# A change to a kernel

A Trainium2 kernel in raw Bass. Each change is traced through the code before it is run; then its result is given, and at the end why.

## The inputs

From the reference program:

~~~python
kernel_name = 'mk_gnn_preln_d2_gnn_r64_a2e471'
~~~

The reference program's inputs, by name, type and shape:

~~~text
x: float32 [100000, 128]
src: int32 [50000]
dst: int32 [50000]
edge_attr_20: float32 [50000, 20]
edge_weight: float32 [50000]
L0_gnn_W_l: float32 [128, 128]
L0_gnn_b_l: float32 [128]
L0_gnn_W_r: float32 [128, 128]
L0_gnn_b_r: float32 [128]
L0_gnn_att: float32 [4, 32]
L0_gnn_bias: float32 [128]
L1_gnn_W_in2f: float32 [128, 128]
L1_gnn_Wf1: float32 [20, 128]
L1_gnn_bf1: float32 [128]
L1_gnn_Wf2: float32 [128, 128]
L1_gnn_bf2: float32 [128]
L1_gnn_Wo1: float32 [128, 128]
L1_gnn_bo1: float32 [128]
L1_gnn_Wo2: float32 [128, 128]
L1_gnn_bo2: float32 [128]
~~~

## The kernel

This version passes the check below. Parts that the changes do not touch are left out, as marked.

~~~python
from contextlib import ExitStack
import concourse.bass as bass
from concourse import mybir
P = 128
F = 128
HEADS = 4
HC = F // HEADS
TILES = 4
C = TILES * P
J = 16
GROUP = J * P
QUADS = J // 4
J_ACT = J - 2
RX = 4
# ... lines 15 to 18 left out
PRE = 8
EARLY = (1, 1)
DEPTH = 24
GSEM = 4
PACK = 7
PR = 32
LAG = 11
LEAD = 4
# ... lines 27 to 33 stand in the diff
BF16 = mybir.dt.bfloat16
I32 = mybir.dt.int32
def turn(k, u):
    return k + u // 2 + 1
def gnn(nc, x, src, dst, edge_attr, edge_weight, W_l, b_l, W_r, b_r, att, bias,
# ... lines 39 to 42 left out
    NC = -(-E // C)
# ... lines 44 to 49 left out
    x1_dram = nc.dram_tensor("x1_dram", (N, F), F32).ap()
    x1_end_dram = nc.dram_tensor("x1_end_dram", (NC, P, TILES * F), F32).ap()
    sum_dram = nc.dram_tensor("sum_dram", (N + C, F), F32).ap()
# ... lines 53 to 58 stand in the diff
    attr_dram = nc.dram_tensor("attr_dram", (NC * C, RBF), F32).ap()
    stage_dram = nc.dram_tensor("stage_dram", (STAGED, 2, P, TILES * F), F32).ap()
    with ExitStack() as ctx:
        def sb(name, shape, dt=F32):
            return ctx.enter_context(nc.sbuf_tensor(name, shape, dt))
        def two(name, shape, dt=F32):
            return [sb(f"{name}{i}", shape, dt) for i in range(2)]
        def sem(name):
            return ctx.enter_context(nc.semaphore(name))
        def sems(name, n=2):
            return [sem(f"{name}{i}") for i in range(n)]
        bank = [ctx.enter_context(nc.psum_tensor(f"bank{i}", [P, 512], F32)) for i in range(8)]
        wl = sb("wl", [P, F]); wr = sb("wr", [P, F]); wlr = sb("wlr", [P, F])
        win = sb("win", [P, F]); wf1 = sb("wf1", [P, TILES * F]); wf2 = sb("wf2", [P, F])
        wo1 = sb("wo1", [P, F]); wo2 = sb("wo2", [P, F])
        ident = sb("ident", [P, P])
# ... lines 75 to 81 stand in the diff
        cols = sb("cols", [P, 8])
        bo_row = sb("bo_row", [P, TILES * F])
        bias_d3 = sb("bias_d3", [3, 4, F], BF16)
        ones3 = sb("ones3", [3, 512], BF16)
# ... lines 86 to 92 left out
        staged = [DEPTH + (2 * i + 1) * (NC - DEPTH) // (2 * STAGED) for i in range(STAGED)]
        def by_dve(b, what):
            return 20 * b + BY_DVE[what]
# ... lines 96 to 112 left out
        stat_d = stat("stat_d", J, 2)
        stat_e = stat("stat_e", 4 * TILES, 2)
        sidx = [sb(f"sidx{i}", [P, 4], I32) for i in range(2)]
        with ExitStack() as place:
            def at(name, shape, dt=F32):
                return place.enter_context(nc.sbuf_tensor(name, shape, dt))
            turned = [at(f"turned{i}", [P, 512]) for i in range(2)]
# ... lines 120 to 125 stand in the diff
        a_hd = [sb(f"a_hd{i}", [P, C]) for i in range(LAG + 1)]
# ... lines 127 to 132 stand in the diff
        a_xo = [sb(f"a_xo{i}", [P, TILES * F]) for i in range(4)]
        p_keep = two("p_keep", [PR, C + 1], BF16)
        p_last = two("p_last", [PR, C + 1], BF16)
        p_score = sb("p_score", [PR, C])
        p_run = sb("p_run", [PR, C + 1])
        p_tail = sb("p_tail", [PR, C + 1])
# ... lines 139 to 145 stand in the diff
        p_dif = sb("p_dif", [PR, 16])
        p_exp = sb("p_exp", [PR, 16])
        p_den = sb("p_den", [PR, 8])
        p_lse = two("p_lse", [PR, 8])
        with ExitStack() as place:
            def at(name, shape, dt=F32):
                return place.enter_context(nc.sbuf_tensor(name, shape, dt))
# ... lines 153 to 156 left out
            keep_b = at("keep_b", [P, C], BF16)
# ... lines 158 to 165 left out
            part3 = at("part3", [3, 3, 2 * F])
            part3b = at("part3b", [3, 2, 2 * F], BF16)
# ... lines 168 to 174 stand in the diff
            b_x = at2("b_x", [P, TILES * F])
            b_fa = at2("b_fa", [P, TILES * 32])
# ... lines 177 to 200 left out
        with ExitStack() as place:
# ... lines 202 to 204 left out
            f_ssp_out = [at(f"f_ssp_out{i}", [P, 512]) for i in range(QUADS)]
            f_sums = d_n + [at(f"f_sums{i}", [P, J * F]) for i in range(RX - RN)]
# ... lines 207 to 213 stand in the diff
        pool_step = sem("pool_step"); sync_step = sem("sync_step")
        setup = sem("setup")
        weights_ready = sem("weights_ready")
        keep_ready = sem("keep_ready"); index_turned = sem("index_turned")
        index_ready = sem("index_ready"); store_setup = sem("store_setup"); parts = sem("parts")
        xd_loaded = sems("xd_loaded", RX); x1_stored = sems("x1_stored", RN)
# ... lines 220 to 223 left out
        keep_loaded = sems("keep_loaded")
        gathered = sems("gathered", GSEM); stage_gathered = sems("stage_gathered"); stage_stored = sem("stage_stored"); stage_loaded = sem("stage_loaded")
        cleared = sem("cleared"); early_scattered = sems("early_scattered"); end_stored = sems("end_stored")
# ... lines 227 to 231 left out
        self_mm = sem("self_mm"); v_mm = sem("v_mm")
        self_relu = sem("self_relu"); v_copied = sem("v_copied"); edge_max = sem("edge_max")
# ... lines 234 to 240 stand in the diff
        b_src_ld = sems("b_src_ld"); sidx_ld = sems("sidx_ld"); b_col_ld = sems("b_col_ld")
        x1_scattered = sems("x1_scattered"); added = sems("added")
# ... lines 243 to 253 left out
        f_x1_ld = sems("f_x1_ld", RX); f_sum_ld = sems("f_sum_ld", RX); out_stored = sems("out_stored", RN)
        f_turned = sem("f_turned"); f_abs = sem("f_abs")
# ... lines 256 to 274 left out
        def _(sp):
            def const(tile, a, loaded=load_const):
                sp.dma_start(tile, a).then_inc(loaded, 16)
            def load(g, slot):
                for q in range(QUADS):
                    sp.dma_start(d_x[slot][:, q * 512:(q + 1) * 512], node_rows(x, g)[:, q * 512:(q + 1) * 512]).then_inc(xd_loaded[slot], 16)
# ... lines 281 to 304 left out
            for g in range(ROUNDS * RX, NG):
                if g == NG - 1:
                    sp.wait_ge(x1_stored[(g - 1) % RN], 16 * QUADS * in_slot[(g - 1) % RN])
# ... lines 308 to 314 stand in the diff
                if isinstance(k, int) and k == NG - 1:
                    sp.dma_start(sum_flat[k * GROUP * F:(N + C) * F].rearrange("(p m) -> p m", p=P), zero[:, :]).then_inc(cleared, 16)
                else:
                    sp.dma_start(sum_flat[bass.ds(k * GROUP * F, GROUP * F)].rearrange("(p m) -> p m", p=P),
                                 zero[:, 0:J * F]).then_inc(cleared, 16)
            def pack_rows(b):
                s = b % 2
                if b >= 2:
                    sp.wait_ge(rows_dve, by_dve(b - 2, "dec"))
                    sp.sem_inc(sync_step, 1)
                for h in range(HEADS):
                    rows = bass.AP(tensor=keep_dram.tensor, offset=PACK * b * C, ap=[[C, 8], [1, C + 1]])
                    sp.dma_start(p_keep[s][8 * h:8 * h + 8, :], rows).then_inc(pack_loaded[s], 16)
                    sp.dma_start(p_last[s][8 * h:8 * h + 8, :], last_dram[PACK * b:PACK * b + 8, :]).then_inc(pack_loaded[s], 16)
            def step_a(t):
                if t % PACK == 2 and t < NC:
                    pack_rows(t // PACK)
                c = t - LAG + 1
                if 0 <= c < NC:
# ... lines 334 to 340 stand in the diff
                    if c >= 2:
                        sp.wait_ge(end_stored[c % 2], 16 * (c // 2))
                    sp.sem_inc(sync_step, 1)
                    sp.dma_start(x1_end_dram[c:c + 1, :, :].rearrange("o p f -> (o p) f"),
                                 a_xo[c % 4][:, :]).then_inc(end_stored[c % 2], 16)
                if t % 2 and t < NC:
                    clear(t // 2)
                if t + DEPTH - LAG - 2 in staged:
                    g = t + DEPTH - LAG - 2
                    i = staged.index(g)
                    if i:
                        sp.wait_ge(stage_loaded, 32 * i)
                        sp.sem_inc(sync_step, 1)
                    for sent in (weighted, x1_ready):
                        sp.wait_ge(sent, g - DEPTH + 1)
                        sp.sem_inc(sync_step, 1)
                    sp.dma_start(a_xs[g % DEPTH][:, :], stage_dram[i, 0, :, :]).then_inc(stage_loaded, 16)
                    sp.dma_start(a_xd[g % DEPTH][:, :], stage_dram[i, 1, :, :]).then_inc(stage_loaded, 16)
            for i in range(RN):
                sp.wait_ge(x1_stored[i], 16 * QUADS * in_slot[i])
                sp.sem_inc(sync_step, 1)
            sp.wait_ge(stage_stored, 32 * STAGED)
            sp.sem_inc(sync_step, 1)
            sp.dma_start(whole[:, :], whole_dram.rearrange("n o -> o n").broadcast_to([PR, NC])).then_inc(whole_loaded, 16)
# ... lines 365 to 370 left out
            def load_rows_b(k, u, t0):
                s = u % 2
                t = 2 * k + u
                if t0 >= 2:
                    sp.wait_ge(b_y_ready, t - 1)
                    sp.sem_inc(sync_step, 1)
                    sp.wait_ge(b_masked, t - 1)
                    sp.sem_inc(sync_step, 1)
                    sp.wait_ge(b_xo_ready, t - 1)
                    sp.sem_inc(sync_step, 1)
                sp.dma_start(b_x[s][:, :], x1_end_dram[bass.ds(NC - 1 - t, 1), :, :].rearrange("o p f -> (o p) f")).then_inc(b_x_ld[s], 16)
                sp.dma_start(b_end[s][:, :], ends[:, bass.ds(TILES * (NC - 1 - t), TILES)]).then_inc(b_x_ld[s], 16)
                if t0 >= 2:
                    sp.wait_ge(x1_scattered[s], late(s) * turn(k, u - 2))
                    sp.sem_inc(sync_step, 1)
                sp.dma_start(sidx[s][:, :], index[:, bass.ds(12 * (NC - 1 - t) + 8, 4)]).then_inc(sidx_ld[s], 16)
                if t0 >= 2:
                    sp.wait_ge(b_fa_turned, t - 1)
                    sp.sem_inc(sync_step, 1)
                sp.dma_start(b_fa[s][:, :].rearrange("p (j r) -> p j r", j=TILES)[:, :, 0:RBF],
                             attr_dram[bass.ds((NC - 1 - t) * C, C), :].rearrange("(j p) r -> p j r", p=P)).then_inc(b_fa_ld[s], 16)
            def step_b(k, u, t0, ahead=True):
# ... lines 393 to 396 left out
                if t0 >= 2:
                    sp.wait_ge(b_msg_ready, t - 1)
                    sp.sem_inc(sync_step, 1)
                sp.dma_start(b_goes[s][:, :], goes_dram[bass.ds(NC - 1 - t, 1), :].broadcast_to([P, C])).then_inc(b_goes_ld[s], 16)
                sp.dma_start(b_w[s][:, :], weight_dram[bass.ds(NC - 1 - t, 1), :].broadcast_to([P, C])).then_inc(b_w_ld[s], 16)
                if t0 >= 2:
                    sp.wait_ge(b_at_ready, t - 1)
                    sp.sem_inc(sync_step, 1)
                sp.dma_start(b_src[s][:, :], src_dram[bass.ds(NC - 1 - t, 1), :].broadcast_to([P, C])).then_inc(b_src_ld[s], 16)
# ... lines 406 to 418 left out
            def load_x1(g, slot):
                sp.dma_start(d_x[slot][:, :], node_rows(x1_dram, g)).then_inc(f_x1_ld[slot], 16)
# ... lines 421 to 429 left out
            for g in range(PRE):
                sp.dma_start(f_pre[g][:, :], node_rows(x1_dram, g)).then_inc(f_x1_ld[g // BATCH], 16)
# ... lines 432 to 447 left out
        def _(pool):
# ... lines 449 to 455 left out
            pool.affine_select(out=ident[:, :], in_=ident[:, :], compare_op=ALU.not_equal, fill=1.0, base=0,
                               pattern=[[-1, P]], channel_multiplier=1).then_inc(pool_setup, 1)
# ... lines 458 to 473 left out
            pool.memset(wf1[:, :], 0.0)
# ... lines 475 to 483 stand in the diff
            pool.iota(dump_i[:, :], pattern=[[P, TILES]], base=N, channel_multiplier=1).then_inc(pool_setup, 1)
# ... lines 485 to 488 left out
            pool.dma_start(flat[0:E * RBF].rearrange("(a b) -> a b", a=400),
                           edge_attr.rearrange("e r -> (e r)").rearrange("(a b) -> a b", a=400)).then_inc(store_setup, 16)
            pad_rows = (NC * C - E) * RBF // 32
            pool.dma_start(flat[E * RBF:NC * C * RBF].rearrange("(a b) -> a b", b=32), zero[0:pad_rows, 0:32]).then_inc(store_setup, 16)
            pool.wait_ge(load_weight, 16 * (2 + 2 * TILES))
            pool.sem_inc(pool_step, 1)
            pool.dma_start(weight_dram, weight_f[0:NC, :]).then_inc(store_setup, 16)
# ... lines 496 to 507 stand in the diff
                if h == 0:
                    if t >= GSEM:
                        pool.wait_ge(gathered[t % GSEM], landed(t - GSEM))
                        pool.sem_inc(pool_step, 1)
                    if t >= DEPTH:
                        pool.wait_ge(weighted, t - DEPTH + 1)
                        pool.sem_inc(pool_step, 1)
                for j in (2 * h, 2 * h + 1):
                    pool.indirect_dma_start(a_xs[t % DEPTH][:, j * F:(j + 1) * F], None, x, column(t, j)).then_inc(gathered[t % GSEM], 16)
            def gather_dst(t, h):
                if h == 0 and t >= DEPTH:
                    pool.wait_ge(x1_ready, t - DEPTH + 1)
                    pool.sem_inc(pool_step, 1)
                for j in (2 * h, 2 * h + 1):
                    pool.indirect_dma_start(a_xd[t % DEPTH][:, j * F:(j + 1) * F], None, x, column(t, TILES + j)).then_inc(gathered[t % GSEM], 16)
            def early_scatters(t):
                s = t % 2
                pool.wait_ge(x1_ready, t + 1)
                if t >= 2:
                    pool.wait_ge(early_scattered[s], 16 * EARLY[s] * (t // 2))
                pool.sem_inc(pool_step, 1)
# ... lines 529 to 531 left out
            def gather_stage(i, j):
                slot = DEPTH - 1 - i % 2
                if j == 0 and i >= 2:
                    pool.wait_ge(stage_stored, 32 * (i - 1))
                    pool.sem_inc(pool_step, 1)
                for rows, n in ((a_xs, 0), (a_xd, TILES)):
# ... lines 538 to 540 left out
            def store_stage(i):
                pool.wait_ge(stage_gathered[i % 2], 128 * (i // 2 + 1))
                if i >= 1:
                    pool.wait_ge(stage_stored, 32 * i)
                pool.sem_inc(pool_step, 1)
# ... lines 546 to 569 stand in the diff
            pool.wait_ge(cleared, 16 * NG)
            def scatters(k, u):
# ... lines 572 to 574 left out
                pool.sem_inc(pool_step, 1)
# ... lines 576 to 579 left out
            def adds(k, u, first=False):
# ... lines 581 to 585 left out
                pool.sem_inc(pool_step, 1)
                for j in range(TILES):
                    pool.indirect_dma_start(sum_dram, bass.IndirectOffsetOnAxis(ap=b_at[s][:, j:j + 1], axis=0),
                                            b_sum[s][:, j * F:(j + 1) * F], None, compute_op=ALU.add).then_inc(added[s], 16)
# ... lines 590 to 599 left out
        def statistics(dve, st, n, six_done, sumdif_done, sq_done, var_done, at, count):
# ... lines 601 to 608 left out
            dve.tensor_tensor(st["var"][:, 0:n], st["sq"][:, 0:n], st["sq2"][:, 0:n], ALU.add).then_inc(var_done, 1)
# ... lines 610 to 620 left out
        def _(dve):
# ... lines 622 to 626 left out
            def output_bias():
# ... lines 628 to 641 left out
                link(dve.scalar_tensor_tensor(out=sel3[:, 1, :], in0=part3b[:, 1, :], scalar=ident[0:3, 1:2], in1=sel3[:, 0, :],
                                              op0=ALU.mult, op1=ALU.add))
                link(dve.scalar_tensor_tensor(out=sel3[:, 0, :], in0=part3[:, 2, :], scalar=ident[0:3, 2:3], in1=sel3[:, 1, :],
                                              op0=ALU.mult, op1=ALU.add))
                for j in range(4):
                    last = dve.tensor_copy(bias_d3[:, j, :], sel3[:, 0, F:2 * F])
                last.then_inc(parts, 1)
            def edge_lists():
# ... lines 650 to 652 left out
                dve.tensor_tensor(keep_b[:, :], rawf[:, 1, :], rawf[:, 3, :], ALU.is_equal).then_inc(keep_ready, 1)
                dve.tensor_scalar(gather_f[:, :], rawf[:, 1, :], float(N - 1), None, ALU.min)
                link(dve.tensor_tensor(goes_f[:, :], rawf[:, 1, :], rawf[:, 2, :], ALU.is_equal))
# ... lines 656 to 661 stand in the diff
                link(dve.tensor_tensor(whole_f[:, :], last_f[:, 0:1], keep_b[:, 0:1], ALU.mult))
                dve.tensor_scalar(last_b[:, 0:C], last_f[:, :], -1.0, FAR, ALU.add, ALU.mult)
                dve.tensor_scalar(last_b[:, C:C + 1], whole_f[:, :], -FAR, None, ALU.mult).then_inc(keep_ready, 1)
            def edge_weights():
# ... lines 666 to 670 left out
                dve.tensor_tensor(wlr[:, :], wl[:, :], wr[:, :], ALU.add)
                for h in range(HEADS):
                    mine = slice(h * HC, (h + 1) * HC)
                    at = slice(8 * h + PACK - 1, 8 * h + PACK)
                    dve.tensor_scalar(att_relu[mine, at], cols[mine, 0:1], 1.0 - SLOPE, None, ALU.mult)
# ... lines 676 to 688 stand in the diff
                    dve.wait_ge(index_turned, 2 + i)
                    dve.tensor_copy(index[:, :].rearrange("p (c i) -> p c i", i=12)[:, :, 4 * i:4 * i + 4],
# ... lines 691 to 711 left out
            def x1_d(g, slot, m, q):
# ... lines 713 to 715 left out
                dve.tensor_tensor(d_x1[slot % RN][:, q * 512:(q + 1) * 512], bank[6 + q % 2][:, :],
                                  d_x[slot][:, q * 512:(q + 1) * 512], ALU.add).then_inc(d_x1_ready, 1)
# ... lines 718 to 764 left out
            def row(ins, b, n):
                ins.then_inc(rows_dve, 1)
                dve.wait_ge(rows_dve, 20 * b + n)
# ... lines 768 to 780 left out
            def tails(b):
# ... lines 782 to 786 left out
                dve.tensor_scalar(p_col[:, 1:2], p_col[:, 0:1], -1.0, None, ALU.mult).then_inc(rows_dve, 1)
            def tail_sums(b):
                dve.wait_ge(rows_act, by_act(b, "tail"))
                dve.tensor_reduce(p_col[:, 2:3], p_tail[:, :], mybir.AxisListType.X, ALU.add).then_inc(rows_dve, 1)
            def tail_logs(b):
                dve.wait_ge(rows_act, by_act(b, "log"))
                row(dve.tensor_tensor(p_col[:, 4:5], p_col[:, 3:4], p_col[:, 0:1], ALU.add), b, 5)
                dve.tensor_scalar(p_own[:, :], own_col[:, :], p_col[:, 4:5], None, ALU.mult).then_inc(rows_dve, 1)
            def carry_max(b):
# ... lines 796 to 808 left out
                dve.tensor_tensor(p_dif[:, 0:PACK], p_own[:, 0:PACK], p_max[:, 1:PACK + 1], ALU.subtract).then_inc(rows_dve, 1)
            def carry_den(b):
                dve.wait_ge(rows_act, by_act(b, "ratio"))
                row(dve.tensor_tensor(p_own[:, 0:PACK], p_exp[:, 0:PACK], whole[:, PACK * b:PACK * b + PACK], ALU.mult), b, 10)
                dve.tensor_tensor_scan(p_den[:, 0:PACK], p_own[:, 0:PACK], p_exp[:, 8:8 + PACK], 1.0, ALU.mult, ALU.add).then_inc(rows_dve, 1)
            def carry_in(b):
                dve.wait_ge(rows_act, by_act(b, "lse"))
                row(dve.tensor_tensor(p_lse[b % 2][:, 1:PACK + 1], p_den[:, 0:PACK], p_max[:, 1:PACK + 1], ALU.add), b, 12)
                row(dve.tensor_tensor(p_own[:, 0:PACK], p_lse[b % 2][:, 0:PACK], own_col[:, 0:PACK], ALU.mult), b, 13)
                row(dve.tensor_reduce(p_col[:, 5:6], p_own[:, 0:PACK], mybir.AxisListType.X, ALU.add), b, 14)
                row(dve.tensor_tensor(p_run[:, 0:1], p_col[:, 5:6], p_keep[b % 2][:, 0:1], ALU.mult), b, 15)
            def run_max(b):
                row(dve.tensor_tensor_scan(p_run[:, 1:C + 1], p_score[:, :], p_keep[b % 2][:, 1:C + 1], p_run[:, 0:1], ALU.max, ALU.mult), b, 16)
                dve.tensor_tensor(p_q[:, :], p_score[:, :], p_run[:, 0:C], ALU.subtract).then_inc(rows_dve, 1)
            def run_den(b):
                dve.wait_ge(rows_act, by_act(b, "down"))
                dve.scalar_tensor_tensor(out=p_dec[:, :], in0=p_dec[:, :], scalar=1.0, in1=p_keep[b % 2][:, 0:C],
                                         op0=ALU.min, op1=ALU.mult).then_inc(rows_dve, 1)
                dve.wait_ge(rows_act, by_act(b, "decayed"))
                dve.wait_ge(rows_dve, by_dve(b, "dec"))
# ... lines 829 to 837 stand in the diff
                back = 0 <= c < NC
                front = t < NC
                b = t // PACK - 1
                phase = t % PACK
                packed = 0 <= b < NC // PACK
                if front:
                    dve.wait_ge(h_dst, t + 1)
                    dve.wait_ge(turned_src, t + 1)
# ... lines 846 to 865 stand in the diff
                    tail_logs(b)
                if packed and phase == 2:
                    carry_in(b)
                if packed and phase == 3:
                    run_den(b)
                if front:
                    dve.wait_ge(v_copied, t + 1)
                    if t >= 1:
# ... lines 874 to 891 stand in the diff
                if t % 2 == 0 and t + 2 < NC:
                    pair = (t + 2) // 2
                    shifts(dve, stat_e[pair % 2], 4 * TILES, rstd, shift, pair + 1)
                if packed and phase == 0:
# ... lines 896 to 903 stand in the diff
                    statistics(dve, stat_e[t // 2], 4 * TILES, six, sumdif, sq, var, t // 2, t // 2 + 1)
# ... lines 905 to 907 left out
            for t in range(NC + LAG):
# ... lines 909 to 937 left out
            def step_b(k, u, t0, ahead=True, front=True, mid=True, back=True):
# ... lines 939 to 941 left out
                if mid:
                    dve.wait_ge(b_hf, t)
                    dve.wait_ge(b_goes_ld[o], 16 * turn(k, u - 1))
                    dve.tensor_tensor_scan(b_fill[o][:, ::-1], b_goes[o][:, ::-1], bank[3][:, ::-1],
                                           0.0 if t0 == 1 else b_fill[s][:, 0:1], ALU.mult, ALU.add).then_inc(b_fill_ready, 1)
                    dve.wait_ge(b_filter, t)
                    dve.wait_ge(b_w_ld[o], 16 * turn(k, u - 1))
                    dve.scalar_tensor_tensor(out=b_t[:, :], in0=bank[4][:, :], scalar=cols[:, 4:5], in1=b_w[o][:, :],
                                             op0=ALU.add, op1=ALU.mult).then_inc(b_t_ready, 1)
# ... lines 951 to 957 left out
                if front:
                    dve.wait_ge(b_ln_done, t + 1)
                    dve.scalar_tensor_tensor(out=b_s1[:, :], in0=bank[1][:, :], scalar=0.0, in1=b_ln[:, :],
                                             op0=ALU.max, op1=ALU.add).then_inc(b_s1_ready, 1)
# ... lines 962 to 966 left out
                if back:
# ... lines 968 to 973 left out
                    dve.tensor_tensor(b_at[s][:, :], b_dup[:, :], b_col[s][:, 0:TILES], ALU.add).then_inc(b_at_ready, 1)
# ... lines 975 to 1002 left out
            def f_ssp(c, q, c0):
# ... lines 1004 to 1006 left out
                dve.scalar_tensor_tensor(out=f_ssp_out[q][:, :], in0=bank[q][:, :], scalar=cols[:, 6:7],
                                         in1=f_ln_out[q % 2][:, :], op0=ALU.max, op1=ALU.add).then_inc(f_s, 1)
            def f_rows(c, q, slot, m, c0):
# ... lines 1010 to 1015 left out
                elif q == 0:
                    dve.wait_ge(f_x1_ld[slot], 16 * BATCH + 16 * (m + 1 - PRE // RX))
                if q == 0 and c0 >= QUADS * RN:
                    dve.wait_ge(out_stored[slot % RN], 16 * (RX // RN * m + slot // RN))
                dve.tensor_tensor(d_x1[slot % RN][:, q * 512:(q + 1) * 512], bank[4 + q][:, :],
                                  rows[:, q * 512:(q + 1) * 512], ALU.add).then_inc(f_out, 1)
# ... lines 1022 to 1038 left out
        def _(act):
# ... lines 1040 to 1085 left out
            def step_a(t):
                front = t < NC
                ahead = t + 1 < NC
                b = t // PACK - 1
                phase = t % PACK
                packed = 0 <= b < NC // PACK
# ... lines 1092 to 1119 left out
                if packed and phase == 3:
                    act.wait_ge(rows_dve, by_dve(b, "scan"))
                    act.activation(p_run[:, 0:C], p_run[:, 0:C], ACT.Ln, bias=1.0).then_inc(rows_act, 1)
                    act.wait_ge(rows_act, by_act(b, "den_log"))
                    act.activation(p_run[:, 0:C], p_run[:, 0:C], ACT.Exp, scale=-1.0).then_inc(rows_act, 1)
# ... lines 1125 to 1129 left out
                if packed and phase == 1:
                    act.wait_ge(rows_dve, by_dve(b, "dif"))
                    act.activation(p_exp[:, 0:PACK], p_dif[:, 0:PACK], ACT.Exp)
                    act.activation(p_exp[:, 8:8 + PACK], p_dif[:, 8:8 + PACK], ACT.Exp).then_inc(rows_act, 1)
                if packed and phase == 2:
                    act.wait_ge(rows_dve, by_dve(b, "q"))
# ... lines 1136 to 1139 left out
                    act.activation(p_up[:, :], p_q[:, :], ACT.Exp).then_inc(rows_act, 1)
# ... lines 1141 to 1238 left out
        def _(pe):
# ... lines 1240 to 1269 left out
            def d_multiply(g, q):
                c = QUADS * g + q
                to = bank[6 + q % 2]
# ... lines 1273 to 1306 left out
            def step_a(t):
                front = t < NC
                ahead = t + 1 < NC
# ... lines 1310 to 1327 stand in the diff
                    pe.wait_ge(h_dst, t + 1)
                    if t >= 1:
                        pe.wait_ge(edge_max, t)
                    pe.matmul(bank[2][:, :], wlr[:, :], hd[:, :], start=True, stop=True).then_inc(self_mm, 1)
                    pe.wait_ge(differed, t + 1)
                    pe.matmul(bank[3][:, :], wl[:, :], a_dif[:, :], start=True, stop=True).then_inc(v_mm, 1)
                if ahead:
                    turn_src(t + 1)
# ... lines 1336 to 1347 stand in the diff
                    to = bank[5][0:PR, :]
# ... lines 1349 to 1351 left out
                    pe.matmul(to, neg_att_relu[:, mine], a_us[:, :], start=(n == 0), stop=False)
                    pe.wait_ge(v_copied, t + 1)
                    pe.matmul(to, neg_att[:, mine], a_xs[t % DEPTH][:, :], start=False, stop=False)
                    pe.wait_ge(edge_max, t + 1)
# ... lines 1356 to 1361 stand in the diff
                step_a(t)
            def step_b(k, u, t0, front=True, mid=True, back=True):
                s = u % 2
                t = 2 * k + u
                if front:
# ... lines 1367 to 1369 left out
                    pe.transpose(bank[0][:, 0:P], b_fa[s][:, :], ident[:, :]).then_inc(b_fa_turned, 1)
# ... lines 1371 to 1473 left out
~~~

## The check

Each version is built for the chip and then run in the instruction-level simulator with its race detector on. The run must end, and the outputs must be finite and agree with the reference within bounds. A version can fail by a data race, a semaphore race, a deadlock, NaN or inf, wrong values, a read of memory that it has not written, or a refusal by the build. The simulator fills memory that was never written with NaN and refuses most reads of bytes that still belong to an earlier tile.

## Change 1, to the kernel above

~~~diff
--- before.py
+++ after.py
@@ -27,7 +27,8 @@
 FAR = 1e30
 BY_DVE = {"max": 3, "sum": 4, "own": 6, "dif": 9, "den": 11, "q": 17, "dec": 18, "scan": 19, "beta": 20}
 BY_ACT = {"score": 1, "tail": 2, "log": 3, "ratio": 4, "lse": 5, "abs": 6, "down": 7, "decayed": 8, "up": 9, "den_log": 10, "rec": 11}
-STAGED = 10
+STAGED = 16
+FIRST = 20
 ALU = mybir.AluOpType
 ACT = mybir.ActivationFunctionType
 F32 = mybir.dt.float32
@@ -53,6 +54,8 @@
     goes_dram = nc.dram_tensor("goes_dram", (NC, C), BF16).ap()
     src_dram = nc.dram_tensor("src_dram", (NC, C), F32).ap()
     keep_dram = nc.dram_tensor("keep_dram", (NC + 2, C), BF16).ap()
+    beta_dram = nc.dram_tensor("beta_dram", (NC // PACK, PR, C), F32).ap()
+    gate_dram = nc.dram_tensor("gate_dram", (NC, C), BF16).ap()
     last_dram = nc.dram_tensor("last_dram", (NC + 1, C + 1), BF16).ap()
     whole_dram = nc.dram_tensor("whole_dram", (NC, 1), F32).ap()
     weight_dram = nc.dram_tensor("weight_dram", (NC, C), F32).ap()
@@ -75,7 +78,7 @@
         att_relu = sb("att_relu", [P, PR + 8])
         neg_att_relu = sb("neg_att_relu", [P, PR + 8])
         neg_att = sb("neg_att", [P, PR + 8])
-        pick = sb("pick", [PR, PACK * P])
+        neg_ident = sb("neg_ident", [P, P])
         own_col = sb("own_col", [PR, 8])
         same_head = sb("same_head", [PR, PR])
         whole = sb("whole", [PR, NC])
@@ -120,6 +123,7 @@
             d_x = [at(f"d_x{i}", [P, J * F]) for i in range(RX)]
             d_n = [at(f"d_n{i}", [P, J * F]) for i in range(RN)]
             d_x1 = [at(f"d_x1{i}", [P, J * F]) for i in range(RN)]
+            f_beside = at("f_beside", [P, J * F])
         a_ns = sb("a_ns", [P, TILES * F])
         a_nd = sb("a_nd", [P, TILES * F])
         a_dif = sb("a_dif", [P, C])
@@ -127,6 +131,7 @@
         a_us = sb("a_us", [P, C])
         a_u = sb("a_u", [P, C])
         a_keep = two("a_keep", [P, C], BF16)
+        a_beta = two("a_beta", [P, C])
         a_gate = sb("a_gate", [P, C])
         a_pv = sb("a_pv", [P, C])
         a_o = two("a_o", [P, C])
@@ -139,7 +144,7 @@
         p_q = sb("p_q", [PR, C])
         p_dec = sb("p_dec", [PR, C])
         p_up = sb("p_up", [PR, C])
-        p_beta = two("p_beta", [PR, C])
+        p_beta = sb("p_beta", [PR, C])
         p_col = sb("p_col", [PR, 8])
         p_own = sb("p_own", [PR, 8])
         p_max = sb("p_max", [PR, 8])
@@ -168,7 +173,9 @@
             sel3 = at("sel3", [3, 2, 2 * F])
             bo1_all = at("bo1_all", [P, P])
             bo2_all = at("bo2_all", [P, F])
+            pick = at("pick", [PR, PACK * HEADS])
             p_own0 = at("p_own0", [PR, 16])
+            gate_b = at("gate_b", [P, C], BF16)
         with ExitStack() as place:
             def at2(name, shape, dt=F32):
                 return [at(f"{name}{i}", shape, dt) for i in range(2)]
@@ -207,7 +214,7 @@
         a_xs = [sb(f"a_xs{i}", [P, TILES * F]) for i in range(DEPTH)]
         a_xd = [sb(f"a_xd{i}", [P, TILES * F]) for i in range(9)]
         with ExitStack() as place:
-            f_pre = [place.enter_context(nc.sbuf_tensor(f"f_pre{i}", [P, J * F], F32)) for i in range(PRE - RX)] + d_x
+            f_pre = [place.enter_context(nc.sbuf_tensor(f"f_pre{i}", [P, J * F], F32)) for i in range(PRE - RX - 1)] + [f_beside] + d_x
         a_xd += [sb(f"a_xd{i}", [P, TILES * F]) for i in range(len(a_xd), DEPTH)]
         load_first = sem("load_first"); load_const = sem("load_const"); pool_setup = sem("pool_setup")
         load_raw = sem("load_raw"); load_weight = sem("load_weight")
@@ -234,7 +241,7 @@
         score_mm = sem("score_mm")
         whole_loaded = sem("whole_loaded"); pack_loaded = sems("pack_loaded")
         rows_dve = sem("rows_dve"); rows_act = sem("rows_act"); row_mm = sem("row_mm")
-        spread = sem("spread"); based = sem("based")
+        beta_stored = sem("beta_stored"); spread = sems("spread"); based = sem("based")
         weighted = sem("weighted"); sum_scan = sem("sum_scan"); out_turned = sem("out_turned")
         x1_ready = sem("x1_ready")
         b_x_ld = sems("b_x_ld"); b_fa_ld = sems("b_fa_ld"); b_goes_ld = sems("b_goes_ld"); b_w_ld = sems("b_w_ld")
@@ -308,7 +315,7 @@
                 store(g, g % RX)
                 if g + RX < NG:
                     load(g + RX, g % RX)
-            sp.wait_ge(store_setup, 128)
+            sp.wait_ge(store_setup, 144)
             sp.wait_ge(index_ready, 3)
             sum_flat = sum_dram.rearrange("n f -> (n f)")
             def clear(k):
@@ -334,7 +341,16 @@
                     if c >= 2:
                         sp.wait_ge(weighted, c - 1)
                         sp.sem_inc(sync_step, 1)
-                    sp.dma_start(a_keep[c % 2][:, :], keep_dram[c:c + 1, :].broadcast_to([P, C])).then_inc(keep_loaded[c % 2], 16)
+                    if c % PACK == 0:
+                        sp.wait_ge(rows_dve, by_dve(c // PACK, "beta"))
+                        sp.sem_inc(sync_step, 1)
+                        sp.dma_start(beta_dram[c // PACK, :, :], p_beta[:, :]).then_inc(beta_stored, 16)
+                        sp.wait_ge(beta_stored, 16 * (c // PACK + 1))
+                        sp.sem_inc(sync_step, 1)
+                    for h in range(HEADS):
+                        p = 8 * h + c % PACK
+                        sp.dma_start(a_beta[c % 2][h * HC:(h + 1) * HC, :], beta_dram[c // PACK, p:p + 1, :].broadcast_to([HC, C])).then_inc(spread[c % 2], 16)
+                    sp.dma_start(a_keep[c % 2][:, :], gate_dram[c:c + 1, :].broadcast_to([P, C])).then_inc(keep_loaded[c % 2], 16)
                 c = t - LAG - 1
                 if 0 <= c < NC:
                     sp.wait_ge(x1_ready, c + 1)
@@ -475,9 +491,9 @@
             pool.memset(pick[:, :], 0.0)
             pool.memset(zero[:, :], 0.0).then_inc(pool_setup, 1)
             pool.wait_ge(pool_setup, 3)
-            pool.affine_select(out=pick[:, :].rearrange("p (c h k) -> p c h k", c=PACK, h=HEADS),
-                               in_=pick[:, :].rearrange("p (c h k) -> p c h k", c=PACK, h=HEADS), compare_op=ALU.not_equal, fill=-1.0, base=0,
-                               pattern=[[-1, PACK], [-8, HEADS], [0, HC]], channel_multiplier=1)
+            pool.affine_select(out=pick[:, :].rearrange("p (c h) -> p c h", c=PACK),
+                               in_=pick[:, :].rearrange("p (c h) -> p c h", c=PACK), compare_op=ALU.not_equal, fill=1.0, base=0,
+                               pattern=[[-1, PACK], [-8, HEADS]], channel_multiplier=1)
             pool.affine_select(out=lower_f[:, :].rearrange("p (j c) -> p j c", j=TILES),
                                in_=lower_f[:, :].rearrange("p (j c) -> p j c", j=TILES), compare_op=ALU.is_ge, fill=1.0, base=0,
                                pattern=[[0, TILES], [-1, P]], channel_multiplier=1)
@@ -496,12 +512,13 @@
             pool.wait_ge(keep_ready, 5)
             pool.sem_inc(pool_step, 1)
             pool.dma_start(keep_dram, keep_b[0:NC + 2, :]).then_inc(store_setup, 16)
+            pool.dma_start(gate_dram, gate_b[0:NC, :]).then_inc(store_setup, 16)
             pool.dma_start(last_dram, last_b[0:NC + 1, :]).then_inc(store_setup, 16)
             pool.dma_start(whole_dram, whole_f[0:NC, :]).then_inc(store_setup, 16)
             pool.dma_start(goes_dram, goes_b[0:NC, :]).then_inc(store_setup, 16)
             pool.dma_start(src_dram, rawf[0:NC, 0, :]).then_inc(store_setup, 16)
             pool.wait_ge(index_ready, 3)
-            pool.wait_ge(store_setup, 128)
+            pool.wait_ge(store_setup, 144)
             def column(t, n):
                 return bass.IndirectOffsetOnAxis(ap=index[:, 12 * t + n:12 * t + n + 1], axis=0)
             def gather_src(t, h):
@@ -546,24 +563,28 @@
                 for n, rows in enumerate((a_xs, a_xd)):
                     pool.dma_start(stage_dram[i, n, :, :], rows[DEPTH - 1 - i % 2][:, :]).then_inc(stage_stored, 16)
             ahead = [(gather_stage, i, j) for i in range(STAGED) for j in range(TILES)]
-            ahead += [(gather, t, h) for t in range(DEPTH) for gather in (gather_src, gather_dst) for h in range(2)]
+            ahead += [(gather, t, h) for t in range(FIRST) for gather in (gather_src, gather_dst) for h in range(2)]
             for n, (gather, t, h) in enumerate(ahead):
                 done = QUADS * (RX + 1) + n * QUADS * (NG - RX - 3) // len(ahead)
                 pool.wait_ge(d_x1_ready, done)
                 pool.sem_inc(pool_step, 1)
                 if n == TILES * STAGED:
                     store_stage(STAGED - 1)
-                    pool.wait_ge(stage_stored, 32 * STAGED)
-                    pool.sem_inc(pool_step, 1)
                 gather(t, h)
             for i in range(RN):
                 pool.wait_ge(x1_stored[i], 16 * QUADS * in_slot[i])
                 pool.sem_inc(pool_step, 1)
+            pool.wait_ge(stage_stored, 32 * STAGED)
+            pool.sem_inc(pool_step, 1)
+            for t in range(FIRST, DEPTH):
+                for h in range(2):
+                    gather_src(t, h)
+                    gather_dst(t, h)
             rest = [(gather, t, h) for t in range(DEPTH, NC) if t not in staged for gather in (gather_src, gather_dst) for h in range(2)]
             done = 0
             for t in range(NC):
                 early_scatters(t)
-                until = min(len(rest), -(-len(rest) * (t + 1) // (NC - LAG - 8)))
+                until = min(len(rest), -(-len(rest) * (t + 1) // (NC - LAG - 6)))
                 for gather, g, h in rest[done:until]:
                     gather(g, h)
                 done = max(done, until)
@@ -656,6 +677,7 @@
                 dve.scalar_tensor_tensor(out=scatter_f[:, :], in0=goes_f[:, :], scalar=float(SKIP), in1=rawf[:, 1, :],
                                          op0=ALU.mult, op1=ALU.add).then_inc(keep_ready, 1)
                 dve.tensor_copy(goes_b[:, :], goes_f[:, :]).then_inc(keep_ready, 1)
+                dve.tensor_scalar(gate_b[:, :], keep_b[:, :], -1.0, None, ALU.mult)
                 dve.memset(last_f[:, C - 1:C], 1.0)
                 link(dve.tensor_tensor_scan(last_f[:, 0:C - 1][:, ::-1], keep_b[:, 1:C][:, ::-1], keep_b[:, 1:C][:, ::-1], 1.0,
                                             ALU.mult, ALU.mult))
@@ -676,13 +698,14 @@
                     dve.tensor_scalar(neg_att_relu[mine, at], cols[mine, 0:1], SLOPE - 1.0, None, ALU.mult)
                     dve.tensor_scalar(neg_att[mine, at], cols[mine, 0:1], -1.0, None, ALU.mult)
                 dve.wait_ge(pool_setup, 4)
-                parts_of = pick[:, :].rearrange("p (c h k) -> p c h k", c=PACK, h=HEADS)[:, :, :, 0]
+                parts_of = pick[:, :].rearrange("p (c h) -> p c h", c=PACK)
+                dve.tensor_scalar(neg_ident[:, :], ident[:, :], -1.0, None, ALU.mult)
                 dve.memset(own_col[:, :], 0.0)
                 dve.tensor_reduce(p_own0[:, 0:HEADS], parts_of.rearrange("p c h -> p h c"), mybir.AxisListType.X, ALU.add)
                 link(dve.tensor_reduce(p_own0[:, 8:8 + PACK], parts_of, mybir.AxisListType.X, ALU.add))
-                dve.tensor_scalar(own_col[:, 0:PACK], p_own0[:, 8:8 + PACK], -1.0, None, ALU.mult)
+                dve.tensor_copy(own_col[:, 0:PACK], p_own0[:, 8:8 + PACK])
                 for k in range(8):
-                    dve.tensor_scalar(same_head[:, :].rearrange("p (h k) -> p h k", k=8)[:, :, k], p_own0[:, 0:HEADS], -1.0, None, ALU.mult)
+                    dve.tensor_copy(same_head[:, :].rearrange("p (h k) -> p h k", k=8)[:, :, k], p_own0[:, 0:HEADS])
                 dve.tensor_tensor(cols[:, 3:4], cols[:, 1:2], cols[:, 2:3], ALU.add).then_inc(weights_ready, 1)
             def index_columns():
                 for i in range(3):
@@ -829,9 +852,9 @@
                 dve.tensor_tensor_scan(p_run[:, 0:C], p_dec[:, :], p_tail[:, 0:C], 0.0, ALU.mult, ALU.add).then_inc(rows_dve, 1)
             def shares(b):
                 dve.wait_ge(rows_act, by_act(b, "rec"))
-                if b >= 2:
-                    dve.wait_ge(spread, PACK * (b - 1))
-                dve.scalar_tensor_tensor(out=p_beta[b % 2][:, :], in0=p_up[:, :], scalar=1.0, in1=p_run[:, 0:C],
+                if b >= 1:
+                    dve.wait_ge(beta_stored, 16 * b)
+                dve.scalar_tensor_tensor(out=p_beta[:, :], in0=p_up[:, :], scalar=1.0, in1=p_run[:, 0:C],
                                          op0=ALU.min, op1=ALU.mult).then_inc(rows_dve, 1)
             def step_a(t):
                 c = t - LAG
@@ -846,20 +869,6 @@
                     if t >= 1:
                         dve.wait_ge(v_mm, t)
                     dve.tensor_tensor(a_dif[:, :], a_hd[t % (LAG + 1)][:, :], bank[0][:, :], ALU.subtract).then_inc(differed, 1)
-                if back:
-                    s = c % 2
-                    dve.wait_ge(spread, c + 1)
-                    dve.wait_ge(keep_loaded[s], 16 * (c // 2 + 1))
-                    dve.scalar_tensor_tensor(out=a_gate[:, :], in0=bank[7][:, :], scalar=1.0, in1=a_keep[s][:, :],
-                                             op0=ALU.add, op1=ALU.mult)
-                    dve.tensor_tensor(a_pv[:, :], bank[7][:, :], a_xs[c % DEPTH][:, :], ALU.mult).then_inc(weighted, 1)
-                    dve.wait_ge(weighted, c + 1)
-                    if c >= 1:
-                        dve.wait_ge(sum_scan, c)
-                    if c >= 2:
-                        dve.wait_ge(out_turned, c - 1)
-                    dve.tensor_tensor_scan(a_o[s][:, :], a_gate[:, :], a_pv[:, :], a_o[1 - s][:, C - 1:C] if c else 0.0,
-                                           ALU.mult, ALU.add).then_inc(sum_scan, 1)
                 if packed and phase == 0:
                     tails(b)
                 if packed and phase == 1:
@@ -874,18 +883,34 @@
                         dve.wait_ge(score_mm, t)
                     dve.scalar_tensor_tensor(out=a_u[:, :], in0=bank[2][:, :], scalar=cols[:, 3:4], in1=a_xs[t % DEPTH][:, :],
                                              op0=ALU.add, op1=ALU.max).then_inc(edge_max, 1)
+                if back:
+                    s = c % 2
+                    dve.wait_ge(spread[s], 64 * (c // 2 + 1))
+                    dve.wait_ge(keep_loaded[s], 16 * (c // 2 + 1))
+                    dve.scalar_tensor_tensor(out=a_gate[:, :], in0=a_beta[s][:, :], scalar=-1.0, in1=a_keep[s][:, :],
+                                             op0=ALU.add, op1=ALU.mult)
+                    dve.tensor_tensor(a_pv[:, :], a_beta[s][:, :], a_xs[c % DEPTH][:, :], ALU.mult).then_inc(weighted, 1)
+                    dve.wait_ge(weighted, c + 1)
+                    if c >= 1:
+                        dve.wait_ge(sum_scan, c)
+                    if c >= 2:
+                        dve.wait_ge(out_turned, c - 1)
+                    dve.tensor_tensor_scan(a_o[s][:, :], a_gate[:, :], a_pv[:, :], a_o[1 - s][:, C - 1:C] if c else 0.0,
+                                           ALU.mult, ALU.add).then_inc(sum_scan, 1)
                 if packed and phase == 1:
                     carry_max(b)
                 if packed and phase == 2:
                     run_max(b)
                 if t + LEAD < NC:
                     sums_a(t + LEAD)
+                if packed and phase == 3:
+                    shares(b)
                 if back:
                     dve.wait_ge(out_turned, c + 1)
                     if c >= 4:
                         dve.wait_ge(end_stored[s], 16 * ((c - 4) // 2 + 1))
                         dve.wait_ge(early_scattered[s], 16 * EARLY[s] * ((c - 4) // 2 + 1))
-                    dve.tensor_tensor(a_xo[c % 4][:, :], bank[6][:, :], a_xd[c % DEPTH][:, :], ALU.add).then_inc(x1_ready, 1)
+                    dve.tensor_tensor(a_xo[c % 4][:, :], bank[6 + c % 2][:, :], a_xd[c % DEPTH][:, :], ALU.add).then_inc(x1_ready, 1)
                 if t % 2 and t + LEAD < NC:
                     pair = (t + LEAD) // 2
                     statistics(dve, stat_e[pair % 2], 4 * TILES, six, sumdif, sq, var, pair, pair + 1)
@@ -896,8 +921,6 @@
                     tail_sums(b)
                 if packed and phase == 1:
                     carry_den(b)
-                if packed and phase == 3:
-                    shares(b)
             for t in range(LEAD):
                 sums_a(t)
                 if t % 2:
@@ -1310,18 +1333,13 @@
                 c = t - LAG
                 back = 0 <= c < NC
                 if back:
-                    b = c // PACK
-                    n = c % PACK
-                    pe.wait_ge(rows_dve, by_dve(b, "beta"))
-                    if c >= 1:
-                        pe.wait_ge(weighted, c)
-                    pe.matmul(bank[7][:, :], pick[:, n * P:(n + 1) * P], p_beta[b % 2][:, :], start=True, stop=True).then_inc(spread, 1)
                     hd = a_hd[c % (LAG + 1)]
-                    if c >= 1:
-                        pe.wait_ge(x1_ready, c)
-                    pe.matmul(bank[6][:, :], ones3[:, 0:P], bias_d3[:, :, :].rearrange("k j f -> k (j f)"), start=True, stop=False)
+                    to = bank[6 + c % 2]
+                    if c >= 2:
+                        pe.wait_ge(x1_ready, c - 1)
+                    pe.matmul(to[:, :], ones3[:, 0:P], bias_d3[:, :, :].rearrange("k j f -> k (j f)"), start=True, stop=False)
                     for j in range(TILES):
-                        last = pe.matmul(bank[6][:, j * F:(j + 1) * F], hd[:, j * P:(j + 1) * P], wl[:, :], start=False, stop=False)
+                        last = pe.matmul(to[:, j * F:(j + 1) * F], hd[:, j * P:(j + 1) * P], wl[:, :], start=False, stop=False)
                     last.then_inc(based, 1)
                 if front:
                     hd = a_hd[t % (LAG + 1)]
@@ -1336,12 +1354,6 @@
                 if t >= PACK and t % PACK == 1 and t // PACK <= NC // PACK:
                     pe.wait_ge(rows_dve, by_dve(t // PACK - 1, "own"))
                     pe.matmul(bank[4][0:PR, 0:8], same_head[:, :], p_own[:, :], start=True, stop=True).then_inc(row_mm, 1)
-                if back:
-                    pe.wait_ge(sum_scan, c + 1)
-                    for j in range(TILES):
-                        last = pe.matmul(bank[6][:, j * F:(j + 1) * F], a_o[c % 2][:, j * P:(j + 1) * P], ident[:, :],
-                                         start=False, stop=(j == TILES - 1))
-                    last.then_inc(out_turned, 1)
                 if front:
                     n = t % PACK
                     mine = slice(PACK - 1 - n, PACK - 1 - n + PR)
@@ -1356,6 +1368,12 @@
                     pe.matmul(to, att_relu[:, mine], a_u[:, :], start=False, stop=(n == PACK - 1)).then_inc(score_mm, 1)
                 if ahead:
                     turn_dst(t + 1)
+                if back:
+                    pe.wait_ge(sum_scan, c + 1)
+                    for j in range(TILES):
+                        last = pe.matmul(bank[6 + c % 2][:, j * F:(j + 1) * F], a_o[c % 2][:, j * P:(j + 1) * P], neg_ident[:, :],
+                                         start=False, stop=(j == TILES - 1))
+                    last.then_inc(out_turned, 1)
             turn_src(0)
             turn_dst(0)
             for t in range(NC + LAG):
~~~

### Trace

1. Hunks in order:
 - `STAGED` goes 10→16 and `FIRST = 20` is new.
 - DRAM `beta_dram` and `gate_dram` are added.
 - `pick` moves to the setup place as [32,28]; `neg_ident` is new.
 - `f_beside` (8 KiB) joins the place of `turned`/`d_x`/`d_n`/`d_x1`.
 - `a_beta` is new (two, 4 KiB). `p_beta` becomes single. `gate_b` is new.
 - `f_pre` loses one own buffer to `f_beside`.
 - Semaphore `beta_stored` is new; `spread` becomes two.
 - `store_setup` waits go 128→144.
 - SP stores beta and broadcasts it.
 - Pool changes `pick`, the `gate_dram` store, gather order and pace (`NC - LAG - 6`).
 - DVE changes `gate_b`, `neg_ident`, `shares` and the moved `back` block.
 - PE alternates banks 6/7 and moves the out-transposes later.

2. `store_setup`: the DMAs are two on `flat`, then weight, keep, gate, last, whole, goes and src. Nine times 16 is 144, which matches both waits.

3. Sign algebra. The old spread gave -beta, the gate was (1-beta)·keep, the product -beta·xs, and the transpose used `ident`. The new gate is (beta-1)·(-keep), the same number. The product is +beta·xs and `neg_ident` restores the sign. `pick` now fills 1.0, and `own_col`/`same_head` copy without negation. Values agree.

4. Setup producers. `gate_b` is written on DVE before the last `keep_ready` increment, and Pool waits `keep_ready, 5` before storing it. `keep_b` was written several instructions and one `link` earlier. `neg_ident` is written before `weights_ready`. `pick` is finished by Pool before `pool_setup` reaches 4, and DVE waits for that. The operands are SBUF fp32/bf16, legal on their engines.

5. Beta path, b = 0: `shares(0)` runs at DVE step t = 10 (10//7-1 = 0, phase 3). SP at t = 10 has c = 0, waits `by_dve(0, "beta")` = 20, stores, waits `beta_stored` 16, then issues four broadcasts (64 on `spread[0]`). DVE back c = 0 at t = 11 waits `spread[0]` 64. For b = 1 both meet at t = 17. `shares(1)` waits `beta_stored` 16 before overwriting `p_beta`, so that reuse is closed. DVE step 17 first consumes c = 6, broadcast by SP at t = 16, so there is no cycle. Full multiples of 64 are waited for.

6. `a_beta` reuse: at c = 2 SP waits `weighted >= 1`, raised by the later of the two readers on the in-order DVE queue. `spread[c % 2]` therefore takes no increment for c+2 before DVE has passed its wait for c.

7. Banks 6/7: PE waits `x1_ready >= c - 1` before restarting bank 6 + c%2, so the read of chunk c-2 is over. The read of c-1 is on the other bank. The Trainium skill's PSUM page says collisions go by bank and quadrant, so different banks are clean. The out-transposes use `start=False` after the bias matmul with `start=True` in the same bank, so they add.

8. Moved blocks, deadlock: at step t PE runs score, then `turn_dst(t+1)`, then waits `sum_scan`. DVE reaches the scan after `edge_max`, which needs `v_copied` of step t and `score_mm` of step t - 1. `shares` now precedes the `out_turned` wait but needs ACT's "rec", fed by `run_den` earlier in the same DVE step. ACT's surrounding lines are left out, so nothing more can be said there.

9. Pool pace: DVE step c+11 calls `sums_a(c+15)` before `x1_ready` c+1, so chunk c+15 must be issued by Pool iteration c-1. All of `rest` is issued at t = NC-18; the last need is c = NC-16. Midway the lead is about 9 - 7c/(NC-17) chunks, still positive. Slots 22 and 23 are gathered for t = 22, 23 only after `stage_stored, 32 * STAGED`, so staging data is safe. `landed` counts are per chunk, so the new src/dst interleave is harmless.

10. Does `f_beside` fit inside the space its later users leave? It sits last in a place that closes before `a_ns`, so the a_/p_ tensors reuse those bytes. `RN` is in a left-out line. `RX // RN * m + slot // RN`, the `% RN` indices and `RX - RN` extra sums suggest 2. The place then has `turned` 4, `d_x` 32, `d_n` 16, `d_x1` 16 and `f_beside` 8 KiB: 77824 bytes, with `f_beside` at 69632–77824.

11. Persistent tensors over the same base, in bytes:
 - `a_ns`, `a_nd`, `a_dif` 6144; `a_hd` 12 × 2048 = 24576; `a_us`, `a_u` 4096.
 - `a_keep` 2048; `a_beta` 4096; `a_gate`, `a_pv` 4096; `a_o` 4096; `a_xo` 8192. Subtotal 57344.
 - `p_keep`, `p_last` 4 × 1026 = 4104; `p_score` 2048; `p_run`, `p_tail` 4104; `p_q`, `p_dec`, `p_up`, `p_beta` 8192.
 - `p_col`, `p_own`, `p_max` 96; `p_dif`, `p_exp` 128; `p_den`, `p_lse` 96.

 The total is 76112, or about 76288 with 32-byte padding. With `p_beta` still two buffers it would have been about 78336 and covered `f_beside`. As written, roughly 1.5 KiB of `f_beside` runs past `p_lse`.

12. What lies there? The next places open at that point: the setup place, then the B place with `b_x` among its first buffers, then the F place, whose first buffers (lines 202 to 204 left out, then `f_ssp_out`) start there. The old layout ended at 69632, below the old p_ end of about 74240, so the overlap is new.

13. Who uses it together? `f_pre` is now three buffers, then `f_beside`, so `f_pre[3]` is `f_beside`. SP loads it with `sp.dma_start(f_pre[g][:, :], node_rows(x1_dram, g))`, and it must hold until group 3 is consumed by `f_rows`. F working buffers at those bytes would be written from group 0. No printed line orders that load against the owner of the overlapping bytes. Before, `f_pre[3]` lay in the later `a_xd` area, clear of the F buffers. The left-out waits at 421–429 could order the load against B, but cannot let F scratch and live x1 rows share bytes.

14. Total space: `f_pre` shrinks from 32 to 24 KiB, under the 30 KiB of the last `a_xd` tiles; the permanent `pick` goes. Growth elsewhere is smaller, so no refusal for space is seen.

15. Weighing: the beta path, signs, banks and gather pace close. The remaining fault is `f_beside` overrunning the p_ tensors into F's (and B's) buffers, assuming `RN` = 2 and stack-like placement. It would be met first as an unordered access between the x1 load and another engine's use of the same SBUF bytes; wrong values would be second. The forecast is a data race, with real doubt from the unseen `RN` and lines 202 to 204.

Verdict before the run: it fails with a data race (chance of passing: 42 in 100).

### Result

The version failed with a data race.

~~~text
RaceCondition: Single-core race (core 0)
READ(f_beside) without proper synchronization with prior op WRITE(f_abs_out0) which is Activation instruction #3854, but this READ is only synchronized with Activation instructions through #3852.
Prior Instruction I-14633 : ACT Activation wait:S[f_turned]>=R[Activation_tmp_14630] out=[dt.float32@f_abs_out0_set:[[512, 128], [1, 512]]] in=[dt.float32@bank0_set:[[512, 128], [1, 512]], dt.float32@cols_set+5:[[8, 128], [1, 1]], 1, 0] func=ActivationFunctionType.Abs  update:S[f_abs]++1
Current Instruction I-11179 : DVE TensorTensor wait:S[f_y]>=16 out=[dt.float32@d_x11_set+1536:[[2048, 128], [1, 512]]] in=[dt.float32@bank7_set:[[512, 128], [1, 512]], dt.float32@f_beside_set+1536:[[2048, 128], [1, 512]]] op=AluOpType.add  update:S[f_out]++1
~~~

## Trying a fix

Step 13 found it: `f_pre[3]` is `f_beside`, whose tail runs past the p_ tensors. DVE's read at `f_beside_set+1536` (group 3, q 3) meets ACT's write of `f_abs_out0`. The repair must keep live rows off F scratch; a fourth own `f_pre` buffer does, without moving other tensors.

~~~diff
--- before.py
+++ after.py
@@ -124,5 +124,4 @@
             d_n = [at(f"d_n{i}", [P, J * F]) for i in range(RN)]
             d_x1 = [at(f"d_x1{i}", [P, J * F]) for i in range(RN)]
-            f_beside = at("f_beside", [P, J * F])
         a_ns = sb("a_ns", [P, TILES * F])
         a_nd = sb("a_nd", [P, TILES * F])
@@ -215,5 +214,5 @@
         a_xd = [sb(f"a_xd{i}", [P, TILES * F]) for i in range(9)]
         with ExitStack() as place:
-            f_pre = [place.enter_context(nc.sbuf_tensor(f"f_pre{i}", [P, J * F], F32)) for i in range(PRE - RX - 1)] + [f_beside] + d_x
+            f_pre = [place.enter_context(nc.sbuf_tensor(f"f_pre{i}", [P, J * F], F32)) for i in range(PRE - RX)] + d_x
         a_xd += [sb(f"a_xd{i}", [P, TILES * F]) for i in range(len(a_xd), DEPTH)]
         load_first = sem("load_first"); load_const = sem("load_const"); pool_setup = sem("pool_setup")
~~~

The fourth buffer again lies in the late `a_xd` area, where the passing kernel had it. Space: the four buffers take 32 KiB against 30 KiB of `a_xd` tiles, but the permanent tensors below shrank by 3584 + 2048 and grew by 4096 + 512, so this peak is 1024 bytes under the old one. The new beta path and banks stay. The remaining doubt is a value fault or a late race that the stop in F hid, which looks small. Chance of passing: 89 in 100.

The patched version passed the check.

The patched version passed, which confirms that a fourth own `f_pre` buffer ends the sharing and that it fits (it was not run on a chip). It cures the fault with no wait added. It gives up the 8 KiB that `f_beside` took off `f_pre`; as the later `a_xd` tiles need 30 KiB there anyway, the peak there grows by 2 KiB. That the tail reaches past the p_ tensors rests on a sum with `RN` 2. Its line is left out, but the message bears it out: the read of `f_beside`, slot 3, writes `d_x11`, and `slot % RN` gives 1 only for 2. The pass does not test the 1024-byte margin itself. The slip shows at no other printed place.

## Why change 1 failed

A place that has closed lends its bytes to whatever is allocated next. A buffer in it may be used in a later phase only where no other tensor on its bytes is in use from its load to its last read. Tensors laid over it that are idle by then keep later places off its bytes, but only as far as they cover it. The rule comes from the code's placement. Before the change `f_pre[3]` had its own bytes, clear of the F scratch.

A chip would likely be harmed too (not run): `f_pre` is loaded in one loop ahead of its use, so ACT's writes for earlier groups would destroy x1 rows that DVE adds later.

The trace in hindsight. The forecast was right. Steps 10 to 13 decided it. Recounting gives the same sums; the old end of about 74240 also holds.

Step 15 is false in naming the pair: "an unordered access between the x1 load and another engine's use". The message names DVE's read of `f_beside` against ACT's write of `f_abs_out0`.

The message confirms the guessed `RN` 2 and agrees with F scratch that starts in the left-out lines 202 to 204; those lines, and the waits at 421–429, stayed unseen. Step 8's ACT side also rested on left-out lines. No second fault showed: the beta path, banks and gather pace pass in the patched version.

To carry over. When a buffer is added to a reused allocation place and read in a later phase, add up in bytes everything placed over it: whatever sticks out beyond those tensors can be given to the next places' buffers, and is safe only if they are not in use at the same time.
